# A change to a kernel

A Trainium2 kernel in Tile for eight cores. Each change is traced through the code before it is run; then its result is given, and at the end why.

## The inputs

From the reference program:

~~~python
kernel_name = 'mk_prb_d1_jaxref_r4_cf94fd'
~~~

The reference program's inputs, by name, type and shape, before any split over the cores:

~~~text
L0_attn_x: bfloat16 [4, 1024, 256]
L0_attn_w_attn: bfloat16 [768, 256]
L0_attn_w_proj: bfloat16 [256, 256]
L0_ffn_gate_w: bfloat16 [8, 256]
L0_ffn_gate_b: bfloat16 [8]
L0_ffn_expert_bias: bfloat16 [8]
L0_ffn_w1: bfloat16 [8, 256, 1024]
L0_ffn_b1: bfloat16 [8, 1024]
L0_ffn_w2: bfloat16 [8, 1024, 256]
L0_ffn_b2: bfloat16 [8, 256]
~~~

## The kernel

This version passes the check below.

~~~python
import numpy as np
import ml_dtypes
import concourse.bass as bass
from concourse import dve_ops, mybir
from concourse.libnrt import PhysicalAddress, get_dma_mask_from_physical, logical_to_physical_core_id
BF = mybir.dt.bfloat16
F32 = mybir.dt.float32
F16 = mybir.dt.float16
I32 = mybir.dt.int32
OP = mybir.AluOpType
AF = mybir.ActivationFunctionType
AX = mybir.AxisListType
SYNC = mybir.DependencyInfo(mybir.DependencyClass.Sync, mybir.DependencyReason.DATA)
NE = 8
CAPS = [168, 116, 96, 86, 76, 68, 62, 56]
OFFS = [sum(CAPS[:j]) for j in range(NE + 1)]
LATE = 6
H = 4
SLOTS, CUT = OFFS[NE], OFFS[3]
TILES = [(t, min(128, SLOTS - t)) for t in range(0, SLOTS, 128)]
ORDER = """
p,1,1 p,0,0 rk,0 ord,0 ex,1,1 rk,1 ord,1 rk,2 lim rk,3 v,1 bo,0 rk,4 r flg bo,1 phi,1,1 ex,0,0 tb r oh_,1 kz_,1,0:G
tk,1 r b1c:A vc,1:A phi,0,0 g,1,1 r kc,1:A oh_,0 kz_,1,1:G p,1,0 r gc,1,1:A ex,1,0 g,1,0 r idh_ ib g,0,1 gc,1,0:A
phi,1,0 ibc g,0,0 kz_,0,0:D gc,0,1:A PT_,5:G kz_,0,1:D tk,0 PT_,0:D v,0 kc,0:D gc,0,0:D p,0,1 vc,0:A PT_,1:D u,0,1
PT_,2:G ex,0,1 PT_,4:D PT_,3:D u,0,2 u,1,0 ue,0,1:A phi,0,1 st,0 sl,0:D ue,0,2:A sc,2 ue,1,0:D u,2,0 sT_,2,2:A
sT_,2,3:D u,0,0 sT_,2,0:A u,1,1 ue,2,0:D ue,0,0:A st,1 ue,1,1:D u,2,1 sT_,2,1:A u,3,1 ue,2,1:D u,3,0 ue,3,1:D d,2,0
ue,3,0:A sc,1 sl,1:D d,1,0 sT_,1,2:D d,1,1 sT_,1,0:A d,1,2 d,3,0 d,3,1 sT_,1,1:A d,3,2 d,3,3 sT_,1,3:A st,2 d,1,3
d,2,1 dc,3:A sc,3 dc,1:A d,2,2 sT_,3,3:D d,2,3 sT_,3,1:A sT_,3,0:D dc,2:A sT_,3,2:A u,5,1 u,4,0 sl,2:A ue,5,1:D u,5,0
ue,4,0:A st,3 d,0,0 ue,5,0:D d,0,1 sl,3:D d,5,0 ssum_ d,0,2 d,5,1 d,5,2 u,6,1 d,5,3 sc,0 ue,6,1:A dc,5:D d,0,3
sT_,0,1:D sT_,0,2:A sT_,0,0:D dc,0:A sT_,0,3:A u,7,1 u,6,0 ue,7,1:A u,4,1 ue,4,1:D ue,6,0:A t,2 tc_,2:D sib_ d,4,0
d,6,0 sm,2:D y,0 sm,1:G sm,3:D d,4,1 yn,0,0 d,4,2 yn,1,0 u,7,0 d,4,3 yn,2,0 d,6,1 ue,7,0:D y,1 dc,4:D d,7,0 yn,0,1
d,6,2 yn,1,1 d,6,3 d,7,1 yn,2,1 d,7,2 d,7,3 dc,6:D y,3 dc,7:D ty,0 yn,0,3 ty,1 tyc,0:A yn,1,3 t,4 yn,2,3 tyc,1:A t,3
tc_,4:A ty,3 tc_,3:A y,2 tyc,3:A t,1 yn,0,2 t,0 tc_,1:A yn,1,2 t,5 yn,2,2 tc_,0:A tw_ tc_,5:A ty,2 twc:D tyc,2:D a,0
c,0,0 c,1,0 c,5,0 c,3,0 c,4,0 a,2 c,2,0 a,1 c,5,1 a,3 c,3,3 c,0,3 c,2,3 c,5,3 c,1,1 c,1,3 c,2,1 c,3,1 c,4,2 c,4,3
c,4,1 c,0,1 c,5,2 c,0,2 c,1,2 c,3,2 c,2,2 fb ob_,0 ob_,3 ob_,1 ob_,2
"""
def input_shard_spec():
    return {"L0_attn_x": (("core_a", "core_b"), "hbm", None)}
def _consts():
    p = np.arange(128)
    blk = (p[:, None, None] // 16 == np.arange(8)[None, :, None]) * np.ones((1, 1, 17))
    e = np.arange(8)
    causal = (p[:, None] <= p[None, :]) * 1.0
    cb = np.concatenate([causal, blk.reshape(128, 136)], 1)
    cb = cb.astype(ml_dtypes.bfloat16)
    cf = np.concatenate(
        [
            np.broadcast_to(e - 8.0, (128, 8)),
            p[:, None] + 128.0 * e[None, :],
            ((p // 16) % 2 == 0)[:, None] * 1.0,
            ((p // 16) % 2 == 1)[:, None] * 1.0,
            np.full((128, 1), 1e-5),
            np.broadcast_to(e * 1.0, (128, 8)),
            np.broadcast_to(np.array(OFFS[:NE]), (128, 8)),
            np.broadcast_to(np.array(CAPS) + 0.75, (128, 8)),
            np.broadcast_to((8 - e) / 32.0, (128, 8)),
            (p[:, None] // 8 == e[None, :]) * 1.0,
            (((p % 8)[:, None, None] == e[None, None, :]) * np.ones((1, 8, 1))).reshape(128, 64),
        ],
        1,
    ).astype(np.float32)
    it = np.concatenate([np.broadcast_to(np.arange(SLOTS), (128, SLOTS)), np.eye(128)], 1).astype(np.float16)
    return cb, cf, it
def kernel(tc, ins, outs):
    nc = tc.nc
    V, S, G, T = nc.vector, nc.scalar, nc.gpsimd, nc.tensor
    x, out = ins["L0_attn_x"], outs[0]
    GROUPS = [list(range(8))]
    cb_np, cf_np, it_np = _consts()
    cb_d = nc.inline_tensor(cb_np, name="c_cb")
    cf_d = nc.inline_tensor(cf_np, name="c_cf")
    it_d = nc.inline_tensor(it_np, name="c_it")
    with tc.sbuf_pool(name="sb", bufs=1) as pool, tc.psum_pool(name="ps", bufs=1) as ps:
        def sb(shape, dt, name):
            return pool.tile(shape, dt, name=name)
        def big(name, dt=F32, shape=None):
            return ps.tile(shape or [128, 512], dt, name=name, tag="big", bufs=4)
        def small(name, shape, dt=F32):
            return ps.tile(shape, dt, name=name, tag="f", bufs=3)
        xs = sb([128, 4, 256], BF, "xs")
        cb = sb([128, 264], BF, "cb")
        cf = sb([128, 123], F32, "cf")
        it = sb([128, SLOTS + 128], F16, "it")
        wa = sb([128, 6, 256], BF, "wa")
        wp = sb([128, 2, 256], BF, "wp")
        gw = sb([8, 256], BF, "gw")
        gb = sb([128, 8], BF, "gb")
        eb = sb([128, 8], BF, "eb")
        w1 = [sb([128, 2, 1024], BF, f"w1_{j}") for j in range(NE)]
        w2 = sb([128, NE, H, 256], BF, "w2")
        w2d = [sb([128, 8 - H if j < LATE else 8, 256], BF, f"w2d{j}") for j in range(NE)]
        b1r = sb([64, 128], BF, "b1r")
        b2 = sb([64, 256], BF, "b2")
        V.memset(b2[:], 0.0)
        warm = sb([128, 128], BF, "warm")
        va = sb([128, 4, 16, 17], BF, "va")
        sin = sb([128, 2, 17], F32, "sin")
        nc.sync.dma_start(out=xs[:], in_=x[0].rearrange("(t p) d -> p t d", p=128))
        nc.sync.dma_start(out=cb[:], in_=cb_d[:, :])
        nc.sync.dma_start(out=gw[:], in_=ins["L0_ffn_gate_w"][:, :])
        S.dma_start(out=wa[:], in_=ins["L0_attn_w_attn"][:, :].rearrange("(t p) d -> p t d", p=128))
        nc.sync.dma_start(out=cf[:], in_=cf_d[:, :])
        nc.sync.dma_start(out=gb[:], in_=ins["L0_ffn_gate_b"][:].partition_broadcast(128))
        nc.sync.dma_start(out=eb[:], in_=ins["L0_ffn_expert_bias"][:].partition_broadcast(128))
        S.preload_act_table_set("natural_log_exp_and_others")
        loads = []
        for e in range(NE):
            loads.append(nc.sync.dma_start(out=w2[:, e], in_=ins["L0_ffn_w2"][e, 0 : 128 * H, :].rearrange("(k p) d -> p k d", p=128)))
            if e == 1:
                nc.sync.dma_start(out=it[:], in_=it_d[:, :])
            if e == 3:
                nc.sync.dma_start(out=wp[:], in_=ins["L0_attn_w_proj"][:, :].rearrange("(t p) d -> p t d", p=128))
                nc.sync.dma_start(out=b1r[:], in_=ins["L0_ffn_b1"][:, :].rearrange("e (t p) -> (e t) p", p=128))
                nc.sync.dma_start(out=b2[0:64:8, :], in_=ins["L0_ffn_b2"][:, :])
        ident, upper, ones = (sb([128, 128], BF, n) for n in ("ident", "upper", "ones"))
        V.memset(ones[:], 1.0)
        G.affine_select(out=ident[:], in_=ones[:], pattern=[[1, 128]], compare_op=OP.is_equal, fill=0.0, base=0, channel_multiplier=-1)
        upper_ins = G.affine_select(out=upper[:], in_=ones[:], pattern=[[1, 128]], compare_op=OP.is_gt, fill=0.0, base=0, channel_multiplier=-1)
        causal, blk = cb[:, 0:128], cb[:, 128:264]
        em8, pslot = cf[:, 0:8], cf[:, 8:16]
        parity = [cf[:, 16:17], cf[:, 17:18]]
        epsc = cf[:, 18:19]
        j8, off8, cap8, tie8 = (cf[:, 19 + 8 * k : 27 + 8 * k] for k in range(4))
        own8, same_f = cf[:, 51:59], cf[:, 59:123]
        iota, id16 = it[:, 0:SLOTS], it[:, SLOTS : SLOTS + 128]
        with tc.manual_schedule(engines={mybir.EngineType.PE, mybir.EngineType.Activation, mybir.EngineType.DVE}):
            V.memset(warm[:], 0.0)
            G.memset(va[:, :, :, 16:17], 1.0)
            G.memset(sin[:], 0.0)
            xr = sb([128, 4, 256], F32, "xr")
            every = sb([128, 8, 4, 256], BF, "every")
            with tc.issue_after(upper_ins.ins):
                G.memset(every[:], 0.0)
            wps = small("wps", [128, 128])
            def dummy(n):
                for _ in range(n):
                    T.matmul(wps[:], lhsT=warm[:], rhs=warm[:], start=True, stop=True)
            def bc_e(a):
                return a.unsqueeze(1).to_broadcast([128, 4, 8])
            def bc_t(a):
                return a.unsqueeze(2).to_broadcast([128, 4, 8])
            dummy(23)
            xT = sb([128, 2, 512], BF, "xT")
            tps = [big("tp", BF, [128, 1024]) for _ in range(2)]
            for k in range(2):
                for i in range(4):
                    T.transpose(tps[k][:, i * 128 : i * 128 + 128], xs[:, i, k * 128 : k * 128 + 128], ident[:])
            gwT = sb([128, 2, 8], BF, "gwT")
            tpg = small("tpg", [128, 1024], BF)
            for k in range(2):
                T.transpose(tpg[:, k * 8 : k * 8 + 8], gw[:, k * 128 : k * 128 + 128], ident[0:8, 0:8])
            waT = sb([128, 2, 768], BF, "waT")
            wpT = sb([128, 2, 256], BF, "wpT")
            tws = []
            def turn_wa(k, lo=0, hi=6):
                if lo == 0:
                    tws.append(big("tw", BF, [128, 1024]))
                for j in range(lo, hi):
                    T.transpose(tws[k][:, j * 128 : j * 128 + 128], wa[:, j, k * 128 : k * 128 + 128], ident[:])
            def waT_copy(k):
                S.copy(waT[:, k, :], tws[k][:, 0:768])
            turn_wa(0, 0, 3)
            st6 = sb([128, 4, 6], F32, "st6")
            mv = sb([128, 4, 2], F32, "mv")
            bias = sb([128, 8], F32, "bias")
            V.bn_stats(st6[:, 0, :], xs[:, 0, :])
            V.bn_stats(st6[:, 1, :], xs[:, 1, :])
            V.tensor_copy(xT[:, 0, :], tps[0][:, 0:512])
            S.copy(gwT[:], tpg[:, 0:16].rearrange("p (k e) -> p k e", k=2))
            S.copy(xT[:, 1, :], tps[1][:, 0:512])
            V.bn_stats(st6[:, 2, :], xs[:, 2, :])
            V.bn_stats(st6[:, 3, :], xs[:, 3, :])
            for i in range(4):
                V.bn_aggr(mv[:, i, :], st6[:, i, :])
            V.tensor_tensor(bias[:], gb[:], eb[:], OP.add)
            zg = small("zg", [128, 8])
            for k in range(2):
                T.matmul(zg[:], lhsT=ones[:], rhs=gwT[:, k, :], start=k == 0, stop=k == 1)
            turn_wa(0, 3, 6)
            z = small("z", [128, 32])
            for i in range(4):
                for k in range(2):
                    T.matmul(z[:, i * 8 : i * 8 + 8], lhsT=xT[:, k, i * 128 : i * 128 + 128], rhs=gwT[:, k, :], start=k == 0, stop=k == 1)
            rstd = sb([128, 4], F32, "rstd")
            lnv = sb([128, 4], F32, "lnv")
            gsum = sb([128, 8], F32, "gsum")
            S.copy(gsum[:], zg[:])
            S.activation(lnv[:], mv[:, :, 1], AF.Ln, bias=epsc)
            S.activation(rstd[:], lnv[:], AF.Exp, scale=-0.5)
            waT_copy(0)
            turn_wa(1)
            dummy(10)
            L = sb([128, 4, 8], F32, "L")
            t0 = sb([128, 4, 8], F32, "t0")
            t1 = sb([128, 4, 8], F32, "t1")
            mx = sb([128, 4], F32, "mx")
            mn = sb([128, 4], F32, "mn")
            oh = sb([128, 4, 8], BF, "oh")
            xn = sb([128, 4, 256], BF, "xn")
            def norm(i):
                if i == 3:
                    return S.activation(xn[:, i, :], xs[:, i, :], AF.Identity, bias=nb[:, i : i + 1], scale=rstd[:, i : i + 1])
                V.tensor_scalar(xn[:, i, :], xs[:, i, :], mv[:, i, 0:1], rstd[:, i : i + 1], OP.subtract, OP.mult)
            nb = sb([128, 4], F32, "nb")
            V.tensor_tensor(t0[:], bc_e(gsum[:]), bc_t(mv[:, :, 0]), OP.mult)
            V.tensor_tensor(L[:], z[:].rearrange("p (t e) -> p t e", e=8), t0[:], OP.subtract)
            V.scalar_tensor_tensor(nb[:], mv[:, :, 0], -1.0, rstd[:], OP.mult, OP.mult)
            V.tensor_tensor(L[:], L[:], bc_t(rstd[:]), OP.mult)
            norm(0)
            norm(3)
            waT_copy(1)
            V.tensor_tensor(L[:], L[:], bc_e(bias[:]), OP.add)
            norm(1)
            V.tensor_reduce(mx[:], L[:], AX.X, OP.max)
            norm(2)
            V.tensor_tensor(t0[:], L[:], bc_t(mx[:]), OP.is_equal)
            V.tensor_tensor(t1[:], t0[:], bc_e(em8), OP.mult)
            V.tensor_reduce(mn[:], t1[:], AX.X, OP.min)
            V.tensor_tensor(oh[:], bc_e(em8), bc_t(mn[:]), OP.is_equal)
            xnT = sb([128, 2, 512], BF, "xnT")
            for k in range(2):
                tp = big("tp", BF, [128, 1024])
                for i in range(4):
                    T.transpose(tp[:, i * 128 : i * 128 + 128], xn[:, i, k * 128 : k * 128 + 128], ident[:])
                (S.copy if k == 0 else V.tensor_copy)(xnT[:, k, :], tp[:, 0:512])
            cnt = small("cnt", [128, 8])
            for i in range(4):
                T.matmul(cnt[:], lhsT=ones[:], rhs=oh[:, i, :], start=i == 0, stop=i == 3)
            pre = small("pre", [128, 4, 8])
            first = True
            for i in range(4):
                for j in range(i):
                    T.matmul(pre[:, i, :], lhsT=ones[:], rhs=oh[:, j, :], start=first, stop=False, skip_group_check=True)
                    first = False
                T.matmul(pre[:, i, :], lhsT=upper[:], rhs=oh[:, i, :], start=first, stop=True, skip_group_check=True)
                first = False
            ct = sb([128, 8], F32, "ct")
            gt = sb([128, 8, 8], F32, "gt")
            rank = sb([128, 8], F32, "rank")
            eqj = sb([128, 8, 8], F32, "eqj")
            off = sb([128, 8], F32, "off")
            idx = sb([128, 4], F32, "idx")
            idh = sb([128, 4], F16, "idh")
            P = sb([128, 4, SLOTS], BF, "P")
            def by_e(a):
                return a.unsqueeze(2).to_broadcast([128, 8, 8])
            def by_j(a):
                return a.unsqueeze(1).to_broadcast([128, 8, 8])
            V.tensor_tensor(ct[:], cnt[:], tie8, OP.add)
            V.tensor_tensor(gt[:], by_j(ct[:]), by_e(ct[:]), OP.is_gt)
            V.tensor_reduce(rank[:], gt[:], AX.X, OP.add)
            V.tensor_tensor(eqj[:], by_e(rank[:]), by_j(j8), OP.is_equal)
            ord_f = sb([1, 8, 8], F32, "ord_f")
            ord_i = sb([1, 8], I32, "ord_i")
            limj = sb([128, 8, 8], F32, "limj")
            limo = sb([128, 64], F32, "limo")
            over = sb([128, 1], F32, "over")
            flag = sb([1, 1], I32, "flag")
            rk = sb([64, 1], F32, "rk")
            perm = sb([64, 64], BF, "perm")
            mine = sb([64, 8], F32, "mine")
            G.tensor_tensor(limj[:], by_e(ct[:]), by_j(cap8), OP.subtract)
            G.tensor_copy(xr[:], xs[:])
            do = {}
            def task(f):
                do[f.__name__] = f
            spin = [0]
            def keep_warm(t):
                for _ in range(spin[-1]):
                    T.matmul(t[:, 0:128], lhsT=warm[:], rhs=warm[:], start=True, stop=True, skip_group_check=True)
            def copy(eng, out_, in_):
                S.copy(out_, in_) if eng == "A" else V.tensor_copy(out_, in_)
            at_sp, w2_at = [], []
            @task
            def ord(_, k):
                if k == 0:
                    V.tensor_tensor(ord_f[:], eqj[0:1].rearrange("p e j -> p j e"), j8[0:1].unsqueeze(1).to_broadcast([1, 8, 8]), OP.mult)
                    return
                with nc.allow_low_precision(reason="one of eight small integers"):
                    V.tensor_reduce(ord_i[:], ord_f[:], AX.X, OP.add)
                for j in range(NE):
                    at_sp.append(nc.values_load(ord_i[0:1, j : j + 1], engines=(mybir.EngineType.SP,), min_val=0, max_val=NE - 1))
                    for k in range(2):
                        loads.append(nc.sync.dma_start(
                            out=w1[j][:, k, :],
                            in_=ins["L0_ffn_w1"][bass.ds(at_sp[j], 1), k * 128 : k * 128 + 128, :].rearrange("a p f -> (a p) f")))
                    if j < LATE:
                        loads.append(nc.sync.dma_start(
                            out=w2d[j][:],
                            in_=ins["L0_ffn_w2"][bass.ds(at_sp[j], 1), 128 * H : 1024, :].rearrange("a (k p) d -> p (a k) d", p=128)))
                for j in range(LATE, NE):
                    for k in (0, 4):
                        loads.append(nc.sync.dma_start(
                            out=w2d[j][:, k : k + 4, :],
                            in_=ins["L0_ffn_w2"][bass.ds(at_sp[j], 1), 128 * k : 128 * k + 512, :].rearrange("a (k p) d -> p (a k) d", p=128)))
                for a, b in zip(loads, loads[4:]):
                    tc.add_manual_dep(b.ins, a.ins.name, SYNC)
            @task
            def r(_):
                j = len(w2_at)
                w2_at.append(nc.values_load(ord_i[0:1, j : j + 1], engines=(mybir.EngineType.PE,), min_val=0, max_val=NE - 1))
            def steps(*fs):
                return lambda _, k, *a: fs[k](*a)
            do["rk"] = steps(
                lambda: V.tensor_tensor(gt[:], eqj[:], by_j(off8), OP.mult),
                lambda: V.tensor_reduce(off[:], gt[:], AX.X, OP.add),
                lambda: V.tensor_tensor(t0[:], pre[:], bc_e(off[:]), OP.add),
                lambda: V.tensor_tensor(t0[:], t0[:], oh[:], OP.mult),
                lambda: V.tensor_reduce(idx[:], t0[:], AX.X, OP.add),
            )
            @task
            def lim(_):
                V.tensor_tensor_reduce(limo[:], eqj[:].rearrange("p e j -> p (e j)"), limj[:].rearrange("p e j -> p (e j)"), 8.0, 0.0, OP.mult, OP.max, over[:])
            @task
            def flg(_):
                S.copy(flag[:], over[0:1, :])
                S.mul(over[:], over[:], 1024.0)
            b1 = sb([128, 80], F32, "b1")
            tmp = {}
            do["bo"] = steps(
                lambda: V.tensor_tensor_reduce(mine[:], rank[0:64, :], own8[0:64, :], 1.0, 0.0, OP.mult, OP.add, rk[:]),
                lambda: V.scalar_tensor_tensor(perm[:].rearrange("p (j f) -> p j f", f=8), j8[0:64].unsqueeze(2).to_broadcast([64, 8, 8]), rk[:, 0:1],
                                               same_f[0:64].rearrange("p (j f) -> p j f", f=8), OP.is_equal, OP.mult),
            )
            @task
            def tb(_):
                tmp["tb"] = small("tb", [128, 80])
                T.matmul(tmp["tb"][:, 0:64], lhsT=b1r[:, :], rhs=perm[:], start=True, stop=False, skip_group_check=True)
                for h in range(2):
                    T.matmul(tmp["tb"][:, 64 + 8 * h : 72 + 8 * h], lhsT=b2[:, h * 128 : h * 128 + 128],
                             rhs=perm[:].rearrange("p (j f) -> p j f", f=8)[:, :, 0], start=False, stop=h == 1, skip_group_check=True)
            @task
            def b1c(eng):
                copy(eng, b1[:], tmp["tb"][:])
            HALVES = [(0, CUT), (CUT, SLOTS)]
            xg = [sb([128, 2, b - a], BF, f"xg{a}") for a, b in HALVES]
            qT = sb([128, 2, 512], BF, "qT")
            kT = sb([128, 2, 512], BF, "kT")
            kz = [sb([128, 2, 512], BF, "kz0"), sb([128, 2, 512], BF, "kz1")]
            kt = sb([128, 4, 256], BF, "kt")
            @task
            def oh_(_, half):
                a, b = HALVES[half]
                for i in range(4):
                    V.tensor_scalar(P[:, i, a:b], iota[:, a:b], idx[:, i : i + 1], None, OP.is_equal)
            @task
            def p(_, which, g):
                pq = tmp["p", which, g] = big("pq")
                keep_warm(pq)
                for k in range(2):
                    c0 = which * 256 + g * 128
                    T.matmul(pq[:], lhsT=waT[:, k, c0 : c0 + 128], rhs=xnT[:, k, :], start=k == 0, stop=k == 1)
            @task
            def ex(_, which, g):
                ex, re = (sb([128, 512], BF, f"{n}{which}{g}") for n in ("ex", "re"))
                tmp["phi", which, g] = ex, re
                S.activation(ex[:], tmp["p", which, g][:], AF.Exp)
                S.activation(re[:], tmp["p", which, g][:], AF.Relu)
            @task
            def phi(_, which, g):
                ex, re = tmp["phi", which, g]
                V.scalar_tensor_tensor((qT, kT)[which][:, g, :], ex[:], 1.0, re[:], OP.min, OP.add)
            @task
            def g(_, half, k):
                a, b = HALVES[half]
                g = tmp["g", half, k] = big("g", F32, [128, b - a])
                keep_warm(g)
                for i in range(4):
                    T.matmul(g[:], lhsT=xn[:, i, k * 128 : k * 128 + 128], rhs=P[:, i, a:b], start=i == 0, stop=i == 3)
            @task
            def gc(eng, half, k):
                copy(eng, xg[half][:, k, :], tmp["g", half, k][:])
            @task
            def v(_, h2):
                pv = tmp["v", h2] = big("pv")
                keep_warm(pv)
                for j in range(2):
                    i = h2 * 2 + j
                    for k in range(2):
                        T.matmul(pv[:, j * 256 : j * 256 + 256], lhsT=xnT[:, k, i * 128 : i * 128 + 128], rhs=waT[:, k, 512:768], start=k == 0, stop=k == 1)
            @task
            def vc(eng, h2):
                copy(eng, va[:, h2 * 2 : h2 * 2 + 2, :, 0:16], tmp["v", h2][:].rearrange("p (j h e) -> p j h e", j=2, e=16))
            @task
            def tk(_, g):
                t = tmp["tk", g] = small("tk", [128, 4, 128], BF)
                for i in range(4):
                    T.transpose(t[:, i, :], kT[:, g, i * 128 : i * 128 + 128], ident[:])
            @task
            def kc(eng, g):
                copy(eng, kt[:, :, g * 128 : g * 128 + 128], tmp["tk", g][:])
            @task
            def kz_(eng, g, par):
                (G if eng == "G" else V).tensor_scalar(kz[par][:, g, :], kT[:, g, :], parity[par], None, OP.mult)
            blk2 = blk.unsqueeze(1).to_broadcast([128, 2, 136])
            Sl = [None] + [sb([128, 2, 136], F32 if c == 4 else BF, f"Sl{c}") for c in range(1, 5)]
            ssum = sb([128, 2, 17], F32, "ssum")
            sib = sb([128, 2, 136], BF, "sib")
            @task
            def st(_, c):
                if c == 0:
                    tmp["st"] = ps.tile([128, 2, 136], F32, name="stp", tag="y", bufs=1)
                for g in range(2):
                    T.matmul(tmp["st"][:, g, :], lhsT=kt[:, c, g * 128 : g * 128 + 128],
                             rhs=va[:, c, g * 8 : g * 8 + 8, :].rearrange("p h e -> p (h e)"), start=c == 0 and g == 0, stop=True, skip_group_check=True)
            @task
            def sl(eng, c):
                if eng == "A":
                    raw = pool.tile([128, 2, 136], BF, name="raw", bufs=2)
                    S.copy(raw[:], tmp["st"][:])
                    G.tensor_tensor(Sl[c + 1][:], raw[:], blk2, OP.mult)
                else:
                    V.tensor_tensor(Sl[c + 1][:], tmp["st"][:], blk2, OP.mult)
            @task
            def ssum_(_):
                V.tensor_reduce(ssum[:], Sl[4][:].rearrange("p g (h e) -> p g e h", e=17), AX.X, OP.add)
                with tc.collective(replica_groups=GROUPS, shared_outs=[sin[:]], sems=1, stream="state") as cc:
                    for arm in tc.SwitchCoreId([mybir.EngineType.Pool], n=128):
                        r = arm.logical % 8
                        peer = logical_to_physical_core_id(arm.logical ^ 1, 0, trn_type="TRN2")
                        if r % 2 == 0:
                            pa = PhysicalAddress.from_phys(peer)
                            cc.remote_dma(sin[:], ssum[:], remote_sem=cc.sems[0], pid=pa.pnc, routing_id=pa.rid,
                                          dma_engine_mask=get_dma_mask_from_physical(arm.pa.phys, peer))
                        else:
                            cc.wait_entry_barrier(synchronizes=[sin[:]])
                            cc.wait_inc(cc.sems[0], bin(get_dma_mask_from_physical(peer, arm.pa.phys)).count("1"), acquire=[sin[:]], expected_ns=3000)
            @task
            def sib_(_):
                V.tensor_tensor(sib[:].rearrange("p g (h e) -> p g h e", e=17), sin[:].unsqueeze(2).to_broadcast([128, 2, 8, 17]),
                                blk2.rearrange("p g (h e) -> p g h e", e=17), OP.mult)
            ibs = sb([128, 512], F16, "ibs")
            PT = sb([128, len(TILES), 512], BF, "PT")
            @task
            def tw_(_):
                tmp["tw"] = small("twp", [128, 2, 256], BF)
                for k in range(2):
                    for j in range(2):
                        T.transpose(tmp["tw"][:, k, j * 128 : j * 128 + 128], wp[:, j, k * 128 : k * 128 + 128], ident[:])
            @task
            def twc(eng):
                copy(eng, wpT[:], tmp["tw"][:])
            @task
            def idh_(_):
                V.tensor_copy(idh[:], idx[:])
            @task
            def ib(_):
                tmp["ib"] = small("ib", [128, 512])
                for i in range(4):
                    T.matmul(tmp["ib"][:, i * 128 : i * 128 + 128], lhsT=idh[:, i : i + 1].to_broadcast([128, 128]), rhs=id16, start=True, stop=True)
            @task
            def ibc(_):
                S.activation(ibs[:], tmp["ib"][:], AF.Identity, bias=over[:, 0:1])
            @task
            def PT_(eng, t):
                (G if eng == "G" else V).tensor_scalar(PT[:, t, :], ibs[:], pslot[:, t : t + 1], None, OP.is_equal)
            yT = sb([128, 2, 4, 128], BF, "yT")
            cm = causal.unsqueeze(1).to_broadcast([128, 4, 128])
            sT = [[sb([128, 4, 128], BF, f"sT{c}{q}") for q in range(4)] for c in range(4)]
            @task
            def sc(_, c):
                cs = slice(c * 128, c * 128 + 128)
                sc = tmp["sc", c] = [big("sc") for _ in range(4)]
                for j in range(4):
                    g, par = j // 2, j % 2
                    for q in range(4):
                        T.matmul(sc[q][:, j * 128 : j * 128 + 128], lhsT=kz[par][32 * q : 32 * q + 32, g, cs], rhs=qT[32 * q : 32 * q + 32, g, cs], start=True, stop=True)
            @task
            def sT_(eng, c, q):
                s3 = tmp["sc", c][q][:].rearrange("p (j q) -> p j q", j=4)
                if eng == "D":
                    V.tensor_tensor(sT[c][q][:], s3, cm, OP.mult)
                else:
                    S.copy(sT[c][q][:], s3)
                    G.affine_select(out=sT[c][q][:], in_=sT[c][q][:], pattern=[[0, 4], [1, 128]], compare_op=OP.is_ge, fill=0.0, base=0, channel_multiplier=-1)
            Sb = [sib] + [sb([128, 2, 136], BF, f"Sb{c}") for c in range(1, 4)]
            @task
            def sm(eng, c):
                (G if eng == "G" else V).tensor_tensor(Sb[c][:], Sl[c][:], sib[:], OP.add)
            @task
            def y(_, c):
                cs = slice(c * 128, c * 128 + 128)
                y = tmp["y", c] = ps.tile([128, 272], F32, name="y", tag="y", bufs=1)
                first = True
                for q in (0, 2, 1, 3):
                    for j in range(4):
                        h = (j // 2) * 8 + 2 * q + j % 2
                        T.matmul(y[:, h * 17 : h * 17 + 17], lhsT=sT[c][q][:, j, :], rhs=va[:, c, h, :], start=first, stop=False, skip_group_check=True)
                        first = False
                for g in range(2):
                    T.matmul(y[:, g * 136 : g * 136 + 136], lhsT=qT[:, g, cs], rhs=Sb[c][:, g, :], start=False, stop=True, skip_group_check=True)
            den = [sb([128, 16], F32, f"den{c}") for c in range(4)]
            yb = [sb([128, 16, 16], BF, f"yb{c}") for c in range(4)]
            def y3(c):
                return tmp["y", c][:].rearrange("p (h e) -> p h e", e=17)
            do["yn"] = steps(
                lambda c: V.tensor_scalar(den[c][:], y3(c)[:, :, 16], 1e-6, None, OP.add),
                lambda c: V.reciprocal(den[c][:], den[c][:]),
                lambda c: V.tensor_tensor(yb[c][:], y3(c)[:, :, 0:16], den[c][:].unsqueeze(2).to_broadcast([128, 16, 16]), OP.mult),
            )
            @task
            def ty(_, c):
                t = tmp["ty", c] = small("ty", [128, 2, 128], BF)
                for g in range(2):
                    T.transpose(t[:, g, :], yb[c][:, g * 8 : g * 8 + 8, :].rearrange("p h e -> p (h e)"), ident[:])
            @task
            def tyc(eng, c):
                copy(eng, yT[:, :, c, :], tmp["ty", c][:])
            yE = sb([128, 2, SLOTS], BF, "yE")
            ys = [sb([128, 256], BF, f"ys{t}") for t in range(len(TILES))]
            hT = [sb([128, 8, CAPS[j]], BF, f"hT{j}") for j in range(NE)]
            ob = sb([128, 4, 256], BF, "ob")
            acc, left, out_order = {}, [len(TILES)] * 4, []
            w2f = w2[:].rearrange("p e f d -> p (e f d)")
            def w2_block(j, f, d, n):
                if j >= LATE:
                    return w2d[j][:, f, d : d + n]
                if f >= H:
                    return w2d[j][:, f - H, d : d + n]
                return w2f[:, bass.ds(w2_at[j] * (256 * H) + (f * 256 + d), n)]
            def groups(j):
                return [(0, 3), (3, 6), (6, 8)] if CAPS[j] > 128 else [(0, 4), (4, 8)]
            @task
            def u(_, j, q):
                n, a = CAPS[j], OFFS[j] - (CUT if OFFS[j] >= CUT else 0)
                src = xg[OFFS[j] >= CUT]
                f0, f1 = groups(j)[q]
                ph = tmp["u", j, q] = small("ph", [128, f1 - f0, n])
                keep_warm(ph[:].rearrange("p f n -> p (f n)"))
                for f in range(f0, f1):
                    for k in range(2):
                        T.matmul(ph[:, f - f0, :], lhsT=w1[j][:, k, f * 128 : f * 128 + 128], rhs=src[:, k, a : a + n], start=k == 0, stop=k == 1)
            @task
            def ue(eng, j, q):
                f0, f1 = groups(j)[q]
                n, ph = CAPS[j], tmp["u", j, q]
                if eng == "A":
                    for f in range(f0, f1):
                        S.activation(hT[j][:, f, :], ph[:, f - f0, :], AF.Relu, bias=b1[:, j * 8 + f : j * 8 + f + 1])
                else:
                    b1j = b1[:, j * 8 + f0 : j * 8 + f1].unsqueeze(2).to_broadcast([128, f1 - f0, n])
                    V.custom_op(dve_ops.TENSOR_ADD_SAT, out=hT[j][:, f0:f1, :], in0=ph[:], in1=b1j, s0=3.4028234e38, s1=0.0)
            @task
            def d(_, j, q):
                n = CAPS[j]
                if q == 0:
                    tmp["d", j] = small("py", [128, 2, n])
                for i in range(4 * q, 4 * q + 4):
                    h, f = i // 8, (i + H) % 8
                    T.matmul(tmp["d", j][:, h, :], lhsT=w2_block(j, f, h * 128, 128), rhs=hT[j][:, f, :], start=i % 8 == 0, stop=i % 8 == 7)
            @task
            def dc(eng, j):
                dst, py = yE[:, :, OFFS[j] : OFFS[j + 1]], tmp["d", j][:]
                if eng == "A":
                    for h in range(2):
                        S.activation(dst[:, h, :], py[:, h, :], AF.Identity, bias=b1[:, 64 + 8 * h + j : 65 + 8 * h + j])
                else:
                    b2j = b1[:, 64:80].rearrange("p (h j) -> p h j", j=8)[:, :, j]
                    V.tensor_tensor(dst, py, b2j.unsqueeze(2).to_broadcast([128, 2, CAPS[j]]), OP.add)
            @task
            def t(_, t):
                a, n = TILES[t]
                yt = tmp["t", t] = small("yt", [128, 256], BF)
                for h in range(2):
                    T.transpose(yt[0:n, h * 128 : h * 128 + 128], yE[:, h, a : a + n], ident[:])
            @task
            def tc_(eng, t):
                n = TILES[t][1]
                copy(eng, ys[t][0:n, :], tmp["t", t][0:n, :])
            @task
            def a(_, i):
                acc[i] = big(f"acc{i}", F32, [128, 256])
                for g in range(2):
                    T.matmul(acc[i][:], lhsT=yT[:, g, i, :], rhs=wpT[:, g, :], start=g == 0, stop=False)
            @task
            def c(_, t, i):
                n = TILES[t][1]
                left[i] -= 1
                T.matmul(acc[i][:], lhsT=PT[0:n, t, i * 128 : i * 128 + 128], rhs=ys[t][0:n, :], start=False, stop=left[i] == 0)
            @task
            def ob_(_, i):
                out_order.append(i)
                V.tensor_tensor(ob[:, i, :], acc[i][:], xr[:, i, :], OP.add)
            @task
            def fb(_):
                crowded = nc.values_load(flag[0:1, 0:1], engines=(mybir.EngineType.PE, mybir.EngineType.Activation, mybir.EngineType.Pool), min_val=0, max_val=4095)
                with tc.If(crowded != 0):
                    for j in range(NE):
                        oj = pool.tile([128, 4, 8], F32, name="oj", bufs=2)
                        G.tensor_tensor(oj[:], oh[:], eqj[:, :, j].unsqueeze(1).to_broadcast([128, 4, 8]), OP.mult)
                        for n in (4, 2, 1):
                            G.tensor_tensor(oj[:, :, 0:n], oj[:, :, 0:n], oj[:, :, n : 2 * n], OP.add)
                        hF = pool.tile([128, 8, 512], BF, name="hF", bufs=1)
                        for f in range(8):
                            pf = ps.tile([128, 512], F32, name="pf", tag="f", bufs=3)
                            for k in range(2):
                                T.matmul(pf[:], lhsT=w1[j][:, k, f * 128 : f * 128 + 128], rhs=xnT[:, k, :], start=k == 0, stop=k == 1)
                            S.activation(hF[:, f, :], pf[:], AF.Relu, bias=b1[:, j * 8 + f : j * 8 + f + 1])
                        for i in range(4):
                            pd = ps.tile([128, 256], F32, name="pd", tag="f", bufs=3)
                            T.matmul(pd[:], lhsT=perm[:, 8 * j : 8 * j + 1].to_broadcast([64, 128]), rhs=b2[:, :], start=True, stop=False)
                            for f in range(8):
                                T.matmul(pd[:], lhsT=hF[:, f, i * 128 : i * 128 + 128], rhs=w2_block(j, f, 0, 256), start=False, stop=f == 7)
                            df = pool.tile([128, 256], F32, name="df", bufs=2)
                            S.activation(df[:], pd[:], AF.Copy, scale=oj[:, i, 0:1])
                            G.tensor_tensor(xr[:, i, :], xr[:, i, :], df[:], OP.add)
            for item in ORDER.split():
                item, _, n = item.partition("+")
                item, _, eng = item.partition(":")
                name, *args = item.split(",")
                spin.append(int(n or 0))
                do[name](eng, *map(int, args))
        o4 = out[:].flatten_outer_dims().rearrange("(r t p) d -> p r t d", p=128, t=4)
        with tc.collective(replica_groups=GROUPS, shared_outs=[every[:]], sems=4) as cc:
            for arm in tc.SwitchCoreId([mybir.EngineType.Pool], n=128):
                r = arm.logical % 8
                root = logical_to_physical_core_id(arm.logical - r, 0, trn_type="TRN2")
                if r:
                    pa = PhysicalAddress.from_phys(root)
                    mask = get_dma_mask_from_physical(arm.pa.phys, root)
                    for i in out_order:
                        cc.remote_dma(every[:, r, i, :], ob[:, i, :], remote_sem=cc.sems[i], pid=pa.pnc, routing_id=pa.rid, dma_engine_mask=mask)
                else:
                    cc.wait_entry_barrier(synchronizes=[every[:]])
                    total = 0
                    for q in range(1, 8):
                        src = logical_to_physical_core_id(arm.logical + q, 0, trn_type="TRN2")
                        total += bin(get_dma_mask_from_physical(src, root)).count("1")
                    for i in out_order:
                        cc.wait_inc(cc.sems[i], total, acquire=[every[:, :, i, :]])
        i, j = sorted(out_order[1:3])
        for p in (slice(out_order[0], out_order[0] + 1), slice(i, j + 1, j - i), slice(out_order[3], out_order[3] + 1)):
            S.dma_start(out=o4[:, 0, p, :], in_=ob[:, p, :])
        for i in out_order:
            nc.sync.dma_start(out=o4[:, 1:8, i, :], in_=every[:, 1:8, i, :])
~~~

## The check

Each version is built for the chip and then run in the instruction-level simulator with its race detector on. The run must end, and the outputs must be finite and agree with the reference within bounds. A version can fail by a data race, a semaphore race, a deadlock, NaN or inf, wrong values, a read of memory that it has not written, or a refusal by the build. The simulator fills memory that was never written with NaN and refuses most reads of bytes that still belong to an earlier tile. Tile gives a tile its slot at its first write; tiles of one tag take their slots in the order in which the code first writes them, while other ready work may be reordered; a deadlock over slots is found when the kernel is built.

## Change 1, to the kernel above

~~~diff
--- before.py
+++ after.py
@@ -52,7 +52,7 @@
             np.full((128, 1), 1e-5),
             np.broadcast_to(e * 1.0, (128, 8)),
             np.broadcast_to(np.array(OFFS[:NE]), (128, 8)),
-            np.broadcast_to(np.array(CAPS) + 0.75, (128, 8)),
+            np.broadcast_to(np.array(CAPS) - 600.0, (128, 8)),
             np.broadcast_to((8 - e) / 32.0, (128, 8)),
             (p[:, None] // 8 == e[None, :]) * 1.0,
             (((p % 8)[:, None, None] == e[None, None, :]) * np.ones((1, 8, 1))).reshape(128, 64),
@@ -583,7 +583,7 @@
                 V.tensor_tensor(ob[:, i, :], acc[i][:], xr[:, i, :], OP.add)
             @task
             def fb(_):
-                crowded = nc.values_load(flag[0:1, 0:1], engines=(mybir.EngineType.PE, mybir.EngineType.Activation, mybir.EngineType.Pool), min_val=0, max_val=4095)
+                crowded = nc.values_load(flag[0:1, 0:1], engines=(mybir.EngineType.PE, mybir.EngineType.Activation, mybir.EngineType.Pool), min_val=0, max_val=16383)
                 with tc.If(crowded != 0):
                     for j in range(NE):
                         oj = pool.tile([128, 4, 8], F32, name="oj", bufs=2)
~~~

### Trace

1. Hunk one replaces the constant `np.array(CAPS) + 0.75` by `np.array(CAPS) - 600.0`, which is `cap8`, columns 35 to 42 of `cf`. Its width stays 8, so no column moves. Hunk two raises `max_val` of the `flag` load from 4095 to 16383. No pool tag, PSUM bank, semaphore or shape is touched.

2. The consumers of `cap8` come first. Only `G.tensor_tensor(limj[:], by_e(ct[:]), by_j(cap8), OP.subtract)` reads it. Before, an entry was count + tie − cap − 0.75, with tie from 1/32 to 8/32. A full expert gave at most −0.5 and one excess token gave at least 0.28. Now the entry is count + tie + 600 − cap.

3. `lim` multiplies by `eqj`, scales by 8.0 and takes a max from 0.0 into `over`. For j=0 the largest expert against cap 168 gives at least 64 + 600 − 168 = 496, times 8, or 3968. For j=7 an empty expert gives about 544, times 8, or 4352. Hence `over` is always positive, on every core and every input.

4. Is the new range bound sufficient? A conservative largest entry is 512.25 + 600 − 56 = 1056.25, times 8, or 8450. That is below 16383, and the smallest is above 0. The int32 `flag` is legal for the load. The bound closes.

5. The branch `tc.If(crowded != 0)` is therefore always entered. Are its operands ready? `w1[j]`, `w2d[j]`, `w2`, `xnT`, `b1`, `perm` and `b2` are written earlier. `b2` is zeroed whole by `V.memset(b2[:], 0.0)` before its rows at step 8 arrive. The bare `r` items in ORDER number six, so `w2_at[0]` to `w2_at[5]` exist. Blocks 6 and 7 go through `j >= LATE` to their own eight chunks.

6. Is the branch arithmetic right? At j=0, `oj` multiplies `oh` by `eqj[:, :, 0]`, and the 4, 2, 1 fold leaves 1 only for tokens of the expert in place 0. `pf` is 128 by 512 fp32, one 2 KiB bank. `perm[:, 8*j]` selects row 8e, which is where `b2` has expert e. A middle trip j=4 reads f 0 to 3 from `w2` and f 4 to 7 from `w2d[4]`. The last, j=7, reads `w2d[7][:, 0..7]`. Summed into `xr`, the dense result covers each token once. GpSimd touches only SBUF there, and ScalarE evacuates `pd`.

7. Order is next: `ob_` reads `xr` after `fb` in program text, and Tile tracks the write by Pool against the read by DVE. `hF` has one buffer, reused after its matmuls; `pf` and `pd` rotate three slots with a reader each. The graph is the one already built for the branch. No race or cycle appears.

8. The other use of `over` is `S.mul(over[:], over[:], 1024.0)`, then `S.activation(ibs[:], tmp["ib"][:], AF.Identity, bias=over[:, 0:1])`. `ibs` is `sb([128, 512], F16, "ibs")`. The bias is at least 3968 × 1024, about 4.06 million. The largest finite fp16 is 65504. Every element of `ibs` therefore exceeds the format. The Trainium skill says ScalarE computes fp32 internally; it does not say that the fp16 output clamps.

9. Does that infinity reach an output? `PT_` compares `ibs` with `pslot`, at most 127 + 128 × 7 = 1023, by `OP.is_equal`. Infinity or a clamped 65504 both give 0. The `c` matmuls then multiply zeros by finite `ys`, so `acc` holds attention alone. The fast MoE path is removed exactly once while the branch adds it. Final values would be finite and right.

10. Does the old constant avoid it? With no excess `over` is 0 and `ibs` holds only slot numbers below 728. So a run that fits its capacities never made this overflow; now all 512 columns on all 128 partitions do so.

11. Weighing: routing, bounds, coverage and ordering close. The one fault is the fp16 overflow in `ibs`, certain on every schedule. It is harmless to the output through `is_equal`, but infinity arises on the way. Whether the run stops at such an intermediate is not printed. The forecast is that infinity in `ibs` is met first, with a correct result through the fallback as the close alternative.

Verdict before the run: it produces NaN or inf (chance of passing: 45 in 100).

### Result

The version produced NaN or inf.

~~~text
concourse.bass_interp.WorkerFailure: Worker process crashed during simulation: 1 (exit code 1), 2 (exit code 1), 3 (exit code 1), 4 (exit code 1), 5 (exit code 1), 6 (exit code 1), 7 (exit code 1), 8 (exit code 1)
Worker 1 raised bass_rust.NonfiniteError: ibs_354 has 65536 nonfinite elements, 100%
(The other workers' errors are in this exception's `raised`, and on stderr.)
~~~

## Trying a fix

Step 8 found it: `ibs_354`, with 65536 nonfinite elements or 100%, is the whole 128 by 512 fp16 tile, offset by `over` times 1024.0. The repair needs a factor that keeps `ibs` finite yet above every `pslot`; `S.mul` serves, as `flag` is copied before it.

~~~diff
--- before.py
+++ after.py
@@ -315,5 +315,5 @@
             def flg(_):
                 S.copy(flag[:], over[0:1, :])
-                S.mul(over[:], over[:], 1024.0)
+                S.mul(over[:], over[:], 4.0)
             b1 = sb([128, 80], F32, "b1")
             tmp = {}
~~~

With `over` from 3968 to 8450, the bias is 15872 to 33800. Slot numbers add at most about 1130, so `ibs` stays below 65504 and above 1023, `PT` stays zero and the fast path adds nothing. The remaining risk is the branch, which now runs for all eight experts: a fault in its values or its ordering could have been hidden by the early stop. Its indexing and coverage close on reading, so this weighs little. Chance of passing: 90 in 100.

The patched version passed the check.

The pass confirms that `ibs` stays finite and that the always-taken fallback is correct in the simulator; the patched version was not run on a chip. The patch cures the overflow and keeps the whole change. It gives up the masking margin: with the old `cap8`, one excess token could give `over` of about 2.25, and 4.0 times that, 9, shifts the slot numbers instead of lifting them all above `pslot`. A clamp in `flg` would serve both constants.

## Why change 1 failed

The deciding rule is the checker's refusal of a nonfinite element, as the message shows; the overflow itself is arithmetic from the code.

The unedited kernel has the same multiply, but `over` was 0 when every expert fitted. An excess of nine tokens would have overflowed there too.

On a chip an infinite `ibs` would also fail `is_equal` against every `pslot` and give zeros, so only the checker objects.

The trace in hindsight. The forecast before the run was right. Step 8 decided it, resting on step 3's lower bound of 3968. Step 11 left open whether an intermediate infinity stops the run; the message settles that it does, at `ibs`. Step 8's doubt about clamping is settled for the simulator only: the values were nonfinite. The patched version still enters the fallback, since `cap8` and the copy into `flag` are unchanged, so its pass supports steps 5 to 7, and step 9 for a finite bias, in the simulator.

To carry over. When a change to a constant enlarges a value that doubles as a flag and as a masking bias, follow it through every scale to the narrowest dtype that stores it, and compare with that dtype's largest finite value.
